# A change to a kernel

A Trainium2 kernel in raw Bass. Each change is traced through the code before it is run; then its result is given, and at the end why.

## The inputs

From the reference program:

~~~python
kernel_name = 'mk_conv_seq_d2_conv_nchw256_r2_a24d8c'
~~~

The reference program's inputs, by name, type and shape:

~~~text
x: float32 [8, 128, 32, 32]
L0_conv_theta_w: float32 [128, 128]
L0_conv_theta_b: float32 [128]
L0_conv_phi_w: float32 [128, 128]
L0_conv_phi_b: float32 [128]
L0_conv_g_w: float32 [128, 128]
L0_conv_g_b: float32 [128]
L0_conv_wz_w: float32 [128, 128]
L0_conv_wz_b: float32 [128]
L0_conv_w: float32 []
L1_conv_Wq: float32 [16, 128]
L1_conv_bq: float32 [16]
L1_conv_Wk: float32 [16, 128]
L1_conv_bk: float32 [16]
L1_conv_Wv: float32 [128, 128]
L1_conv_bv: float32 [128]
L1_conv_gamma: float32 []
L1_conv_Wf: float32 [128, 256]
L1_conv_bf: float32 [128]
~~~

## The kernel

This version passes the check below.

~~~python
from contextlib import ExitStack
import concourse.bass as bass
from concourse import mybir
B, C, N, CK = 8, 128, 1024, 16
P = 128
HALF = N // 2
TPB = HALF // P
KT = N // P
CPB = 4
ROW = 32
KROWS = 3 * ROW
BLOCKS = []
for _i in range(B + 2):
    if _i < B:
        BLOCKS.append((0, _i, 0))
    if 0 <= _i - 2:
        BLOCKS.append((1, _i - 2, 1))
    if _i < B:
        BLOCKS.append((0, _i, 1))
    if 0 <= _i - 1 < B:
        BLOCKS.append((1, _i - 1, 0))
UNITS = TPB * len(BLOCKS)
PERIOD = 16
LOOP_FROM, LOOP_TRIPS = 20, 5
LOOP_TO = LOOP_FROM + PERIOD * LOOP_TRIPS
LAST_STEP = UNITS + 7
def block_index(layer, b, h):
    return BLOCKS.index((layer, b, h))
def _schedule():
    at = {k: ([], []) for k in range(-1, LAST_STEP)}
    def put(k, when, *groups):
        at[k][when].extend(groups)
    put(-1, 0, ("theta", 0, 0), ("theta", 0, 1), ("phi", 0, 0), ("phi", 0, 1), ("setup", 0, 0))
    put(0, 0, ("g", 0, 0))
    put(1, 0, ("g", 0, 1))
    put(7, 1, ("theta", 1, 0), ("theta", 1, 1), ("phi", 1, 0), ("phi", 1, 1))
    put(10, 1, ("y", 0, 0))
    put(12, 0, ("z", 0, 0))
    put(13, 1, ("g", 1, 0), ("g", 1, 1))
    put(14, 1, ("y", 0, 1))
    put(15, 1, ("z", 0, 1), ("k", 0, 0), ("k", 0, 1), ("q", 0, 0))
    put(16, 0, ("theta", 2, 0), ("q", 0, 1))
    put(17, 0, ("theta", 2, 1), ("f", 0, 0))
    put(18, 0, ("phi", 2, 0), ("v", 0, 0))
    put(19, 0, ("phi", 2, 1), ("v", 0, 1), ("f", 0, 1))
    for i in range(2, B):
        k = LOOP_FROM + PERIOD * (i - 2)
        put(k, 0, ("y", i - 1, 0))
        put(k + 1, 1, ("z", i - 1, 0))
        put(k + 2, 0, ("g", i, 0))
        put(k + 3, 0, ("y", i - 1, 1), ("g", i, 1))
        put(k + 4, 1, ("z", i - 1, 1))
        put(k + 5, 0, ("r", i - 2, 0))
        put(k + 7, 1, ("k", i - 1, 0))
        put(k + 8, 0, ("k", i - 1, 1), ("q", i - 1, 0))
        put(k + 9, 0, ("f", i - 1, 0))
        put(k + 10, 0, ("q", i - 1, 1))
        if i + 1 < B:
            put(k + 11, 1, ("theta", i + 1, 0))
            put(k + 12, 0, ("theta", i + 1, 1), ("phi", i + 1, 0))
            put(k + 13, 0, ("phi", i + 1, 1))
        put(k + 13, 1, ("r", i - 2, 1))
        put(k + 14, 0, ("v", i - 1, 0))
        put(k + 15, 0, ("v", i - 1, 1), ("f", i - 1, 1))
    t = LOOP_FROM + PERIOD * (B - 2)
    put(t, 0, ("y", B - 1, 0))
    put(t + 1, 1, ("z", B - 1, 0))
    put(t + 2, 1, ("y", B - 1, 1))
    put(t + 3, 1, ("z", B - 1, 1), ("k", B - 1, 0), ("k", B - 1, 1), ("q", B - 1, 0))
    put(t + 4, 0, ("q", B - 1, 1))
    put(t + 5, 0, ("r", B - 2, 0))
    put(t + 7, 0, ("f", B - 1, 0))
    put(t + 8, 0, ("r", B - 2, 1))
    put(t + 9, 1, ("v", B - 1, 0), ("v", B - 1, 1))
    put(t + 11, 0, ("f", B - 1, 1))
    put(t + 12, 0, ("r", B - 1, 0))
    put(t + 16, 0, ("r", B - 1, 1))
    return at
SCHEDULE = _schedule()
ORDER = {}
for _k in range(-1, LAST_STEP):
    for _g in SCHEDULE[_k][0] + SCHEDULE[_k][1]:
        ORDER[_g] = len(ORDER)
GROUPS_PER_PERIOD = sum(len(SCHEDULE[k][0] + SCHEDULE[k][1]) for k in range(LOOP_FROM, LOOP_FROM + PERIOD))
SPLIT_X = {-1: 0, 2: 1, 14: 2, **{LOOP_FROM + PERIOD * (i - 2) + 9: i + 1 for i in range(2, B - 1)}}
KEEP_X = {-1: 0, 2: 1, **{LOOP_FROM + PERIOD * (i - 2) + 6: i for i in range(2, B)}}
LOAD_X = {-1: 0, 0: 1, 3: 2, **{LOOP_FROM + PERIOD * (i - 2) + 7: i + 1 for i in range(2, B - 1)}}
W_THETA, W_PHI, W_G, W_Z, W_F2, W_F1, W_V, W_Q = range(0, 8 * P, P)
W_K = W_Q + CK
W_COLS = 7 * P + 2 * CK
SPLIT_COLS = 5 * P
def build(nc, x, weights_t, columns, qk_bias, g_bias, gates, out):
    f32, f32r = mybir.dt.float32, mybir.dt.float32r
    ALU, ACT, AX = mybir.AluOpType, mybir.ActivationFunctionType, mybir.AxisListType
    with ExitStack() as ctx:
        def sb(name, shape, dt=f32):
            return ctx.enter_context(nc.sbuf_tensor(name, shape, dt))
        def sem(name):
            return ctx.enter_context(nc.semaphore(name))
        w_all = sb("w_all", [P, W_COLS])
        w_hi = sb("w_hi", [P, SPLIT_COLS], f32r)
        w_lo = sb("w_lo", [P, SPLIT_COLS], f32r)
        wqk = sb("wqk", [P, 2, 3, ROW])
        wqk_hi = sb("wqk_hi", [P, 2, KROWS], f32r)
        wqk_lo = sb("wqk_lo", [P, 2, KROWS], f32r)
        wv = sb("wv", [P, P])
        wv_hi = sb("wv_hi", [P, P], f32r)
        wv_lo = sb("wv_lo", [P, P], f32r)
        v_bias = sb("v_bias", [P, P])
        g_bias_rows = sb("g_bias_rows", [P, P])
        bv_cols = sb("bv_cols", [P, P])
        col = sb("col", [P, 5])
        qk_b = sb("qk_b", [P, 2])
        gate = sb("gate", [P, 2])
        keep = sb("keep", [P, 2])
        ident = sb("ident", [P, P])
        ones = sb("ones", [P, P])
        ones_r = sb("ones_r", [P, P], f32r)
        zero = sb("zero", [P, 1])
        warm = sb("warm", [P, 1])
        x_raw = sb("x_raw", [P, N])
        x_hi = sb("x_hi", [P, N], f32r)
        x_lo = sb("x_lo", [P, N], f32r)
        x_keep_0 = sb("x_keep_0", [P, N])
        x_keep = sb("x_keep", [P, N])
        theta_hi = sb("theta_hi", [P, N], f32r)
        theta_lo = sb("theta_lo", [P, N], f32r)
        phi_hi = sb("phi_hi", [P, N], f32r)
        phi_lo = sb("phi_lo", [P, N], f32r)
        g_full = sb("g_full", [P, HALF])
        g_hi = sb("g_hi", [P, N], f32r)
        g_lo = sb("g_lo", [P, N], f32r)
        v_full = sb("v_full", [P, HALF])
        v_hi = sb("v_hi", [P, N], f32r)
        v_lo = sb("v_lo", [P, N], f32r)
        q_op = sb("q_op", [KROWS, N], f32r)
        k_op = sb("k_op", [KROWS, N], f32r)
        probs = sb("probs", [P, 2, N])
        pt_hi = sb("pt_hi", [P, 2, KT, HALF], f32r)
        pt_lo = sb("pt_lo", [P, 2, KT, HALF], f32r)
        neg_max = sb("neg_max", [P, 4])
        row_sum = sb("row_sum", [P, 4, TPB])
        r_inv = sb("r_inv", [P, 4, TPB])
        r_hi = sb("r_hi", [P, TPB], f32r)
        r_lo = sb("r_lo", [P, TPB])
        diag_hi = sb("diag_hi", [P, HALF], f32r)
        diag_lo = sb("diag_lo", [P, HALF], f32r)
        r_rows = sb("r_rows", [P, HALF])
        ut = sb("ut", [P, 2, HALF])
        y_full = sb("y_full", [P, HALF])
        y_hi = sb("y_hi", [P, HALF], f32r)
        y_lo = sb("y_lo", [P, HALF], f32r)
        z_full = sb("z_full", [P, HALF])
        z_hi = sb("z_hi", [P, N], f32r)
        z_lo = sb("z_lo", [P, N], f32r)
        f_part = sb("f_part", [P, N])
        o_sb = sb("o_sb", [P, N])
        scores = ctx.enter_context(nc.psum_tensor("scores", [P, 2, N], f32))
        trans = ctx.enter_context(nc.psum_tensor("trans", [P, N], f32))
        accum = ctx.enter_context(nc.psum_tensor("accum", [P, HALF], f32))
        misc = ctx.enter_context(nc.psum_tensor("misc", [P, HALF], f32))
        weights_loaded = sem("weights_loaded")
        rest_loaded = sem("rest_loaded")
        small_loaded = sem("small_loaded")
        x_loaded = sem("x_loaded")
        ident_ready = sem("ident_ready")
        consts_ready = sem("consts_ready")
        zero_ready = sem("zero_ready")
        w_split = sem("w_split")
        wqk_made = sem("wqk_made")
        wqk_split = sem("wqk_split")
        setup_done = sem("setup_done")
        wv_split = sem("wv_split")
        x_split = sem("x_split")
        x_kept = sem("x_kept")
        scores_ready = sem("scores_ready")
        max_ready = sem("max_ready")
        probs_ready = sem("probs_ready")
        trans_ready = sem("trans_ready")
        pt_hi_ready = sem("pt_hi_ready")
        pt_lo_ready = sem("pt_lo_ready")
        pv_done = sem("pv_done")
        accum_drained = sem("accum_drained")
        r_inv_ready = sem("r_inv_ready")
        misc_ready = sem("misc_ready")
        misc_drained = sem("misc_drained")
        op_hi_ready = sem("op_hi_ready")
        r_split = sem("r_split")
        keep_made = sem("keep_made")
        diag_ready = sem("diag_ready")
        g_split = sem("g_split")
        v_split = sem("v_split")
        y_split = sem("y_split")
        z_split = sem("z_split")
        out_ready = sem("out_ready")
        stored = [sem("stored_0"), sem("stored_1")]
        def units(k, it):
            return k + 1 + PERIOD * it
        def banks(k, bank, it):
            return 2 * k + bank + 1 + 2 * PERIOD * it
        def blocks(gb, it):
            return gb + 1 + (PERIOD // TPB) * it
        def chunks(gb, c, it):
            return CPB * gb + c + 1 + PERIOD * it
        def groups(group, it):
            return ORDER[group] + 1 + GROUPS_PER_PERIOD * it
        def halves(b, h, it, each=1):
            return each * (2 * b + h + 1) + 2 * each * it
        def ops(kind, b, h, it):
            kinds = ("theta", "phi", "q", "k")
            before = [g for g in ORDER if g[0] in kinds and ORDER[g] <= ORDER[(kind, b, h)]]
            return len(before) + 8 * it
        def out_count(gb, it):
            return sum(1 for n in range(gb + 1) if BLOCKS[n][0] == 1) + 2 * it
        def cols(h):
            return slice(h * HALF, (h + 1) * HALF)
        def f(ap):
            return ap.bitcast(f32)
        def steps(engine, emit):
            for k in range(-1, LOOP_FROM):
                emit(k, 0)
            with engine.Fori(0, LOOP_TRIPS) as it:
                for k in range(LOOP_FROM, LOOP_FROM + PERIOD):
                    emit(k, it)
            for k in range(LOOP_TO, LAST_STEP):
                emit(k, 0)
        def slot(gb):
            layer, _, h = BLOCKS[gb]
            return 2 * layer + h
        def last_of_slot(gb):
            layer, b, h = BLOCKS[gb]
            return block_index(layer, b - 1, h) if b else gb - PERIOD // TPB
        def drained_block(k):
            gb, off = divmod(k - 10, TPB)
            return gb if off == 0 and 0 <= gb < len(BLOCKS) else None
        def summed_block(k):
            gb, off = divmod(k - 5, TPB)
            return gb if off == 0 and 0 <= gb < len(BLOCKS) else None
        block = ctx.enter_context(nc.Block())
        @block.sync
        def _(sp):
            sp.dma_start(x_raw[:, :], x[0]).then_inc(x_loaded, 16)
            sp.dma_start(col[:, :], columns).then_inc(small_loaded, 16)
            sp.dma_start(qk_b[:, :], qk_bias).then_inc(small_loaded, 16)
            sp.dma_start(gate[:, :], gates.partition_broadcast(P)).then_inc(small_loaded, 16)
            sp.dma_start(g_bias_rows[:, :], g_bias.partition_broadcast(P)).then_inc(small_loaded, 16)
            def emit(k, it):
                if k in LOAD_X and k >= 0:
                    b = LOAD_X[k]
                    sp.wait_ge(x_kept, b + it)
                    sp.dma_start(x_raw[:, :], x[b + it]).then_inc(x_loaded, 16)
                gb = drained_block(k)
                if gb is not None and BLOCKS[gb][0] == 1:
                    _, b, h = BLOCKS[gb]
                    sp.wait_ge(out_ready, out_count(gb, it))
                    sp.dma_start(out[b + it, :, cols(h)], o_sb[:, cols(h)]).then_inc(stored[h], 16)
            steps(sp, emit)
            for h in range(2):
                sp.wait_ge(stored[h], 16 * B)
        @block.tensor
        def _(pe):
            def three(dst, hi_l, lo_l, hi_r, lo_r):
                nc.tensor.matmul(dst, hi_l, hi_r, start=True, stop=False)
                nc.tensor.matmul(dst, hi_l, lo_r, start=False, stop=False)
                return nc.tensor.matmul(dst, lo_l, hi_r, start=False, stop=True)
            def unit_scores(k, it):
                layer, b, h = BLOCKS[k // TPB]
                t = k % TPB
                if k >= 2:
                    pe.wait_ge(probs_ready, units(k - 2, it))
                if t == 0 and layer == 0:
                    pe.wait_ge(misc_drained, groups(("phi", b, 1), it))
                if t == 0 and layer == 1:
                    pe.wait_ge(misc_drained, groups(("q", b, 0) if h == 0 else ("q", b, 1), it))
                for half in range(2):
                    dst = scores[:, k % 2, cols(half)]
                    if layer == 0:
                        queries = slice(TPB * h + t, N, KT)
                        last = three(dst, theta_hi[:, queries], theta_lo[:, queries],
                                     phi_hi[:, cols(half)], phi_lo[:, cols(half)])
                    else:
                        q0 = h * HALF + t * P
                        last = nc.tensor.matmul(dst, q_op[:, q0:q0 + P], k_op[:, cols(half)], start=True, stop=True)
                last.then_inc(scores_ready, 1)
            def unit_transposes(k, it):
                pe.wait_ge(probs_ready, units(k, it))
                for bank in range(2):
                    if k >= 1:
                        pe.wait_ge(pt_lo_ready, banks(k - 1, bank, it))
                    for n in range(4 * bank, 4 * bank + 4):
                        last = nc.tensor.transpose(trans[:, n * P:(n + 1) * P], probs[:, k % 2, n * P:(n + 1) * P],
                                                   ident[:, :])
                    last.then_inc(trans_ready, 1)
            def value_chunk(gb, c, it):
                layer, b, h = BLOCKS[gb]
                hi, lo = (g_hi, g_lo) if layer == 0 else (v_hi, v_lo)
                if c == 0:
                    pe.wait_ge(pt_lo_ready, banks(TPB * gb + TPB - 1, 1, it))
                    pe.wait_ge(g_split if layer == 0 else v_split, halves(b, 1, it, 2))
                    if gb:
                        pe.wait_ge(accum_drained, blocks(gb - 1, it))
                for n in range(2 * c, 2 * c + 2):
                    tile = slice(n * P, (n + 1) * P)
                    p_hi, p_lo = pt_hi[:, gb % 2, n, :], pt_lo[:, gb % 2, n, :]
                    nc.tensor.matmul(accum[:, :], hi[:, tile], p_hi, start=(n == 0), stop=False)
                    nc.tensor.matmul(accum[:, :], hi[:, tile], p_lo, start=False, stop=False)
                    last = nc.tensor.matmul(accum[:, :], lo[:, tile], p_hi, start=False, stop=(n == KT - 1))
                last.then_inc(pv_done, 1)
            def small(group, it):
                kind, b, h = group
                if ORDER[group]:
                    pe.wait_ge(misc_drained, ORDER[group] + GROUPS_PER_PERIOD * it)
                if kind in ("theta", "phi"):
                    w0 = W_THETA if kind == "theta" else W_PHI
                    pe.wait_ge(x_split, 2 * (b + 1) + 2 * it)
                    last = three(misc[:, :], w_hi[:, w0:w0 + P], w_lo[:, w0:w0 + P], x_hi[:, cols(h)], x_lo[:, cols(h)])
                elif kind in ("g", "v"):
                    if kind == "g":
                        pe.wait_ge(x_split, 2 * (b + 1) + 2 * it)
                        m_hi, m_lo, r_h, r_l = x_hi, x_lo, w_hi[:, W_G:W_G + P], w_lo[:, W_G:W_G + P]
                    else:
                        pe.wait_ge(z_split, halves(b, h, it, 2))
                        m_hi, m_lo, r_h, r_l = z_hi, z_lo, wv_hi[:, :], wv_lo[:, :]
                    for n in range(4):
                        tile = slice(h * HALF + n * P, h * HALF + (n + 1) * P)
                        last = three(misc[:, n * P:(n + 1) * P], m_hi[:, tile], m_lo[:, tile], r_h, r_l)
                elif kind == "y":
                    pe.wait_ge(accum_drained, blocks(block_index(0, b, h), it))
                    for n in range(4):
                        last = nc.tensor.transpose(misc[:, n * P:(n + 1) * P], ut[:, h, n * P:(n + 1) * P], ident[:, :])
                elif kind == "z":
                    pe.wait_ge(y_split, halves(b, h, it, 2))
                    last = three(misc[:, :], w_hi[:, W_Z:W_Z + P], w_lo[:, W_Z:W_Z + P], y_hi[:, :], y_lo[:, :])
                elif kind in ("q", "k"):
                    i = 0 if kind == "q" else 1
                    pe.wait_ge(z_split, halves(b, h, it, 2))
                    last = three(misc[0:KROWS, :], wqk_hi[:, i, :], wqk_lo[:, i, :], z_hi[:, cols(h)], z_lo[:, cols(h)])
                elif kind == "f":
                    last = three(misc[:, :], w_hi[:, W_F2:W_F2 + P], w_lo[:, W_F2:W_F2 + P],
                                 z_hi[:, cols(h)], z_lo[:, cols(h)])
                elif kind == "r":
                    pe.wait_ge(diag_ready, 2 * out_count(block_index(1, b, h), it))
                    nc.tensor.matmul(misc[:, :], ones_r[:, :], diag_hi[:, :], start=True, stop=False)
                    last = nc.tensor.matmul(misc[:, :], ones_r[:, :], diag_lo[:, :], start=False, stop=True)
                else:
                    pe.wait_ge(consts_ready, 4)
                    nc.tensor.matmul(misc[:, 0:P], w_all[:, W_V:W_V + P], w_all[:, W_F1:W_F1 + P], start=True, stop=True)
                    last = nc.tensor.matmul(misc[:, P:2 * P], bv_cols[:, :], w_all[:, W_F1:W_F1 + P],
                                            start=True, stop=True)
                last.then_inc(misc_ready, 1)
            pe.wait_ge(w_split, 2)
            def emit(k, it):
                if 0 <= k < UNITS:
                    unit_scores(k, it)
                if k == 0:
                    pe.wait_ge(w_split, 4)
                    pe.wait_ge(ident_ready, 2)
                if k == 15:
                    pe.wait_ge(wqk_split, 2)
                if k == 18:
                    pe.wait_ge(wv_split, 2)
                before, after = SCHEDULE[k]
                for group in before:
                    small(group, it)
                gb, c = divmod(k - 6, CPB)
                if 0 <= gb < len(BLOCKS):
                    value_chunk(gb, c, it)
                for group in after:
                    small(group, it)
                if 0 <= k - 1 < UNITS:
                    unit_transposes(k - 1, it)
            steps(pe, emit)
        @block.scalar
        def _(act):
            act.dma_start(w_all[:, 0:2 * P], weights_t[:, 0:2 * P]).then_inc(weights_loaded, 16)
            act.dma_start(w_all[:, 2 * P:W_COLS], weights_t[:, 2 * P:W_COLS]).then_inc(rest_loaded, 16)
            act.wait_ge(consts_ready, 1)
            nc.scalar.activation(warm[:, :], ones[:, 0:1], ACT.Exp)
            act.wait_ge(small_loaded, 64)
            def unit_exp(k, it):
                gb, t = divmod(k, TPB)
                act.wait_ge(max_ready, units(k, it))
                if k >= 2:
                    act.wait_ge(trans_ready, banks(k - 2, 1, it))
                if t == 0 and gb >= 5:
                    act.wait_ge(r_inv_ready, blocks(last_of_slot(gb), it))
                nc.scalar.activation(probs[:, k % 2, :], scores[:, k % 2, :], ACT.Exp, bias=neg_max[:, k % 4:k % 4 + 1],
                                     accum_out=row_sum[:, slot(gb), t:t + 1]).then_inc(probs_ready, 1)
            def unit_hi(k, it):
                gb, t = divmod(k, TPB)
                for bank in range(2):
                    act.wait_ge(trans_ready, banks(k, bank, it))
                    if t == 0 and bank == 0 and gb >= 2:
                        act.wait_ge(pv_done, chunks(gb - 2, CPB - 1, it))
                    nc.scalar.activation(pt_hi[:, gb % 2, 4 * bank:4 * bank + 4, t * P:(t + 1) * P],
                                         trans[:, cols(bank)].rearrange("p (n q) -> p n q", n=4),
                                         ACT.Copy).then_inc(pt_hi_ready, 1)
            def small(group, it):
                kind, b, h = group
                if kind not in ("theta", "phi", "q", "k", "f", "r"):
                    return
                act.wait_ge(misc_ready, groups(group, it))
                if kind in ("theta", "phi"):
                    dst, c = (theta_hi, 0) if kind == "theta" else (phi_hi, 1)
                    nc.scalar.activation(dst[:, cols(h)], misc[:, :], ACT.Identity,
                                         bias=col[:, c:c + 1]).then_inc(op_hi_ready, 1)
                elif kind in ("q", "k"):
                    dst, c = (q_op, 0) if kind == "q" else (k_op, 1)
                    nc.scalar.activation(dst[:, cols(h)], misc[0:KROWS, :], ACT.Identity,
                                         bias=qk_b[0:KROWS, c:c + 1]).then_inc(op_hi_ready, 1)
                elif kind == "f":
                    if b > 0:
                        act.wait_ge(out_ready, out_count(block_index(1, b - 1, h), it))
                    nc.scalar.activation(f_part[:, cols(h)], misc[:, :], ACT.Identity,
                                         bias=col[:, 4:5]).then_inc(misc_drained, 1)
                else:
                    nc.scalar.activation(r_rows[:, :], misc[:, :], ACT.Copy).then_inc(misc_drained, 1)
            def keep_x(b, it):
                act.wait_ge(x_split, 2 * b + 2 + 2 * it)
                if b >= 2:
                    act.wait_ge(misc_drained, groups(("z", b - 1, 1), it))
                dst = x_keep_0 if b == 0 else x_keep
                nc.scalar.activation(dst[:, :], x_raw[:, :], ACT.Identity, scale=keep[:, 0:1],
                                     bias=keep[:, 1:2]).then_inc(x_kept, 1)
            def emit(k, it):
                gb = drained_block(k)
                if gb is not None and BLOCKS[gb][0] == 0:
                    _, b, h = BLOCKS[gb]
                    act.wait_ge(pv_done, chunks(gb, CPB - 1, it))
                    if b > 0:
                        act.wait_ge(misc_ready, groups(("y", b - 1, h), it))
                    nc.scalar.activation(ut[:, h, :], accum[:, :], ACT.Copy).then_inc(accum_drained, 1)
                if 0 <= k - 2 < UNITS:
                    unit_hi(k - 2, it)
                if 0 <= k - 1 < UNITS:
                    unit_exp(k - 1, it)
                for group in SCHEDULE[k][0] + SCHEDULE[k][1]:
                    small(group, it)
                if k in KEEP_X:
                    if k < 0:
                        act.wait_ge(keep_made, 2)
                    keep_x(KEEP_X[k], it)
            steps(act, emit)
        @block.vector
        def _(dve):
            nc.vector.memset(ones[:, :], 1.0).then_inc(consts_ready, 1)
            nc.vector.memset(ones_r[:, :].bitcast(f32), 1.0).then_inc(consts_ready, 1)
            nc.vector.memset(wqk[:, :, :, :], 0.0).then_inc(wqk_made, 1)
            dve.wait_ge(weights_loaded, 16)
            nc.vector.tensor_copy(w_hi[:, 0:2 * P], w_all[:, 0:2 * P]).then_inc(w_split, 1)
            dve.wait_ge(w_split, 1)
            nc.vector.tensor_tensor(w_lo[:, 0:2 * P], w_all[:, 0:2 * P], f(w_hi[:, 0:2 * P]),
                                    ALU.subtract).then_inc(w_split, 1)
            dve.wait_ge(small_loaded, 64)
            def late_setup():
                rest = slice(2 * P, SPLIT_COLS)
                dve.wait_ge(rest_loaded, 16)
                nc.vector.tensor_copy(w_hi[:, rest], w_all[:, rest]).then_inc(w_split, 1)
                dve.wait_ge(w_split, 3)
                nc.vector.tensor_tensor(w_lo[:, rest], w_all[:, rest], f(w_hi[:, rest]),
                                        ALU.subtract).then_inc(w_split, 1)
                dve.wait_ge(consts_ready, 2)
                nc.vector.tensor_scalar(bv_cols[:, :], ones[:, :], col[:, 3:4], None, ALU.mult).then_inc(consts_ready, 1)
                nc.vector.tensor_scalar(qk_b[:, 0:1], qk_b[:, 0:1], CK ** -0.5, None, ALU.mult).then_inc(consts_ready, 1)
                dve.wait_ge(wqk_made, 1)
                for i, (w0, scale) in enumerate(((W_Q, CK ** -0.5), (W_K, 1.0))):
                    for n in range(3):
                        nc.vector.tensor_scalar(wqk[:, i, n, 0:CK], w_all[:, w0:w0 + CK], scale, None,
                                                ALU.mult).then_inc(wqk_made, 1)
                dve.wait_ge(wqk_made, 7)
                flat = wqk[:, :, :, :].rearrange("p i n c -> p i (n c)")
                nc.vector.tensor_copy(wqk_hi[:, :, :], flat).then_inc(wqk_split, 1)
                dve.wait_ge(wqk_split, 1)
                nc.vector.tensor_tensor(wqk_lo[:, :, :], flat, f(wqk_hi[:, :, :]), ALU.subtract).then_inc(wqk_split, 1)
            def unit_max(k, it):
                dve.wait_ge(scores_ready, units(k, it))
                if k >= 4:
                    dve.wait_ge(probs_ready, units(k - 4, it))
                nc.vector.tensor_reduce(neg_max[:, k % 4:k % 4 + 1], scores[:, k % 2, :], AX.X, ALU.max,
                                        negate=True).then_inc(max_ready, 1)
            def unit_lo(k, it):
                gb, t = divmod(k, TPB)
                for bank in range(2):
                    dve.wait_ge(pt_hi_ready, banks(k, bank, it))
                    if t == 0 and bank == 0 and gb >= 2:
                        dve.wait_ge(pv_done, chunks(gb - 2, CPB - 1, it))
                    at = (slice(None), gb % 2, slice(4 * bank, 4 * bank + 4), slice(t * P, (t + 1) * P))
                    nc.vector.tensor_tensor(pt_lo[at], trans[:, cols(bank)].rearrange("p (n q) -> p n q", n=4),
                                            f(pt_hi[at]), ALU.subtract).then_inc(pt_lo_ready, 1)
            def small(group, it):
                kind, b, h = group
                if kind in ("f", "r"):
                    return
                if kind in ("theta", "phi", "q", "k"):
                    dve.wait_ge(op_hi_ready, ops(kind, b, h, it))
                    if kind in ("theta", "phi"):
                        (hi, lo), c = ((theta_hi, theta_lo), 0) if kind == "theta" else ((phi_hi, phi_lo), 1)
                        nc.vector.scalar_tensor_tensor(lo[:, cols(h)], misc[:, :], col[:, c:c + 1], f(hi[:, cols(h)]),
                                                       ALU.add, ALU.subtract).then_inc(misc_drained, 1)
                    else:
                        dst, c, r0 = (q_op, 0, ROW) if kind == "q" else (k_op, 1, 2 * ROW)
                        rows = slice(r0, r0 + ROW)
                        nc.vector.scalar_tensor_tensor(dst[rows, cols(h)], misc[rows, :], qk_b[rows, c:c + 1],
                                                       f(dst[rows, cols(h)]), ALU.add,
                                                       ALU.subtract).then_inc(misc_drained, 1)
                    return
                dve.wait_ge(misc_ready, groups(group, it))
                four = misc[:, :].rearrange("p (n c) -> p n c", n=4)
                if kind in ("g", "v"):
                    full, bias, split = (g_full, g_bias_rows, g_split) if kind == "g" else (v_full, v_bias, v_split)
                    if 2 * b + h:
                        dve.wait_ge(split, halves(b, h, it, 2) - 2)
                    if kind == "v" and (b, h) == (0, 0):
                        dve.wait_ge(setup_done, 1)
                    nc.vector.tensor_tensor(full[:, :].rearrange("p (n c) -> p n c", n=4), four,
                                            bias[:, :].unsqueeze(1).broadcast_to([P, 4, P]),
                                            ALU.add).then_inc(misc_drained, 1)
                elif kind == "y":
                    if 2 * b + h:
                        dve.wait_ge(y_split, halves(b, h, it, 2) - 2)
                    gb = block_index(0, b, h)
                    dve.wait_ge(r_inv_ready, blocks(gb, it))
                    nc.vector.tensor_tensor(y_full[:, :].rearrange("p (n c) -> p n c", n=4), four,
                                            r_inv[:, slot(gb), :].unsqueeze(2).broadcast_to([P, 4, P]),
                                            ALU.mult).then_inc(misc_drained, 1)
                elif kind == "z":
                    if 2 * b + h:
                        dve.wait_ge(z_split, halves(b, h, it, 2) - 2)
                    dve.wait_ge(x_kept, b + 1 + it)
                    keep_of = x_keep_0 if b == 0 else x_keep
                    nc.vector.scalar_tensor_tensor(z_full[:, :], misc[:, :], gate[:, 0:1], keep_of[:, cols(h)],
                                                   ALU.mult, ALU.add).then_inc(misc_drained, 1)
                else:
                    nc.vector.tensor_scalar(v_bias[:, :], misc[:, P:2 * P], gate[:, 1:2], None,
                                            ALU.mult).then_inc(setup_done, 1)
                    nc.vector.tensor_scalar(wv[:, :], misc[:, 0:P], gate[:, 1:2], None,
                                            ALU.mult).then_inc(misc_drained, 1)
                    dve.wait_ge(misc_drained, groups(group, it))
                    nc.vector.tensor_copy(wv_hi[:, :], wv[:, :]).then_inc(wv_split, 1)
                    dve.wait_ge(wv_split, 1)
                    nc.vector.tensor_tensor(wv_lo[:, :], wv[:, :], f(wv_hi[:, :]), ALU.subtract).then_inc(wv_split, 1)
            def emit(k, it):
                gb = drained_block(k)
                if gb is not None and BLOCKS[gb][0] == 1:
                    _, b, h = BLOCKS[gb]
                    dve.wait_ge(pv_done, chunks(gb, CPB - 1, it))
                    dve.wait_ge(misc_drained, groups(("r", b, h), it))
                    if b > 0:
                        dve.wait_ge(stored[h], 16 * b + 16 * it)
                    nc.vector.tensor_tensor(o_sb[:, cols(h)], accum[:, :], r_rows[:, :],
                                            ALU.mult).then_inc(accum_drained, 1)
                gb = summed_block(k)
                if gb is not None:
                    dve.wait_ge(probs_ready, units(TPB * gb + TPB - 1, it))
                    nc.vector.reciprocal(r_inv[:, slot(gb), :], row_sum[:, slot(gb), :]).then_inc(r_inv_ready, 1)
                if 0 <= k - 2 < UNITS:
                    unit_lo(k - 2, it)
                for n, group in enumerate(SCHEDULE[k][0]):
                    if group[0] == "setup":
                        late_setup()
                    small(group, it)
                if 0 <= k < UNITS:
                    unit_max(k, it)
                for group in SCHEDULE[k][1]:
                    small(group, it)
            steps(dve, emit)
        @block.gpsimd
        def _(pool):
            nc.gpsimd.memset(zero[:, :], 0.0).then_inc(zero_ready, 1)
            nc.gpsimd.memset(ident[:, :], 0.0).then_inc(ident_ready, 1)
            pool.wait_ge(zero_ready, 1)
            pool.wait_ge(small_loaded, 64)
            def round_to(hi, full):
                return nc.gpsimd.tensor_tensor(hi, full, zero[:, :].broadcast_to([P, full.shape[1]]), ALU.add)
            def split_x(b, it):
                pool.wait_ge(x_loaded, 16 * (b + 1) + 16 * it)
                if b > 0:
                    pool.wait_ge(misc_ready, groups(("g", b - 1, 1), it))
                round_to(x_hi[:, :], x_raw[:, :]).then_inc(x_split, 1)
                pool.wait_ge(x_split, 2 * b + 1 + 2 * it)
                nc.gpsimd.tensor_tensor(x_lo[:, :], x_raw[:, :], f(x_hi[:, :]), ALU.subtract).then_inc(x_split, 1)
            def parts(full, hi, lo, done, count):
                round_to(hi, full).then_inc(done, 1)
                pool.wait_ge(done, count - 1)
                nc.gpsimd.tensor_tensor(lo, full, f(hi), ALU.subtract).then_inc(done, 1)
            def small(group, it):
                kind, b, h = group
                if kind not in ("g", "v", "y", "z"):
                    return
                pool.wait_ge(misc_drained, groups(group, it))
                if kind == "g":
                    if b > 0:
                        pool.wait_ge(pv_done, chunks(block_index(0, b - 1, 1), CPB - 1, it))
                    parts(g_full[:, :], g_hi[:, cols(h)], g_lo[:, cols(h)], g_split, halves(b, h, it, 2))
                elif kind == "v":
                    if b > 0:
                        pool.wait_ge(pv_done, chunks(block_index(1, b - 1, 1), CPB - 1, it))
                    parts(v_full[:, :], v_hi[:, cols(h)], v_lo[:, cols(h)], v_split, halves(b, h, it, 2))
                elif kind == "y":
                    if 2 * b + h:
                        last = ("z", b, 0) if h else ("z", b - 1, 1)
                        pool.wait_ge(misc_ready, groups(last, it))
                    parts(y_full[:, :], y_hi[:, :], y_lo[:, :], y_split, halves(b, h, it, 2))
                else:
                    if b > 0:
                        pool.wait_ge(misc_ready, groups(("f", b - 1, 1), it))
                    parts(z_full[:, :], z_hi[:, cols(h)], z_lo[:, cols(h)], z_split, halves(b, h, it, 2))
            def emit(k, it):
                if k in SPLIT_X:
                    split_x(SPLIT_X[k], it)
                if k == -1:
                    pool.wait_ge(ident_ready, 1)
                    nc.gpsimd.affine_select(out=ident[:, :], in_=ident[:, :], compare_op=ALU.not_equal, fill=1.0, base=0,
                                            pattern=[[-1, P]], channel_multiplier=1).then_inc(ident_ready, 1)
                    nc.gpsimd.tensor_scalar(keep[:, 0:1], gate[:, 0:1], -1.0, 1.0, ALU.mult, ALU.add).then_inc(keep_made, 1)
                    nc.gpsimd.tensor_tensor(keep[:, 1:2], gate[:, 0:1], col[:, 2:3], ALU.mult).then_inc(keep_made, 1)
                gb = summed_block(k - 1)
                if gb is not None and BLOCKS[gb][0] == 1:
                    _, b, h = BLOCKS[gb]
                    n = out_count(gb, 0)
                    pool.wait_ge(r_inv_ready, blocks(gb, it))
                    if n > 1 or not isinstance(it, int):
                        last = ORDER["r", b, 0] if h else ORDER["r", b - 1, 1] if b else ORDER["r", b, 1] - GROUPS_PER_PERIOD
                        pool.wait_ge(misc_ready, last + 1 + GROUPS_PER_PERIOD * it)
                    round_to(r_hi[:, :], r_inv[:, slot(gb), :]).then_inc(r_split, 1)
                    pool.wait_ge(r_split, 2 * n - 1 + 4 * it)
                    nc.gpsimd.tensor_tensor(r_lo[:, :], r_inv[:, slot(gb), :], f(r_hi[:, :]), ALU.subtract).then_inc(r_split, 1)
                    pool.wait_ge(r_split, 2 * n + 4 * it)
                    eye = ident[:, :].unsqueeze(1).broadcast_to([P, TPB, P])
                    for diag, r in ((diag_hi, f(r_hi[:, :])), (diag_lo, r_lo[:, :])):
                        nc.gpsimd.tensor_tensor(diag[:, :].rearrange("p (n q) -> p n q", n=TPB), eye,
                                                r.unsqueeze(2).broadcast_to([P, TPB, P]), ALU.mult).then_inc(diag_ready, 1)
                for group in SCHEDULE[k][0] + SCHEDULE[k][1]:
                    small(group, it)
                gb = drained_block(k)
                if gb is not None and BLOCKS[gb][0] == 1:
                    _, b, h = BLOCKS[gb]
                    pool.wait_ge(accum_drained, blocks(gb, it))
                    pool.wait_ge(misc_drained, groups(("f", b, h), it))
                    nc.gpsimd.tensor_tensor(o_sb[:, cols(h)], o_sb[:, cols(h)], f_part[:, cols(h)],
                                            ALU.add).then_inc(out_ready, 1)
            steps(pool, emit)
def kernel(x, L0_conv_theta_w, L0_conv_theta_b, L0_conv_phi_w, L0_conv_phi_b, L0_conv_g_w, L0_conv_g_b,
           L0_conv_wz_w, L0_conv_wz_b, L0_conv_w, L1_conv_Wq, L1_conv_bq, L1_conv_Wk, L1_conv_bk, L1_conv_Wv,
           L1_conv_bv, L1_conv_gamma, L1_conv_Wf, L1_conv_bf):
    import numpy as np
    import concourse.bacc as bacc
    from concourse.bass_utils import run_bass_kernel_spmd
    def a(v):
        return np.asarray(v)
    f1, f2 = a(L1_conv_Wf)[:, :C], a(L1_conv_Wf)[:, C:]
    qk = np.zeros((P, 2), np.float32)
    for n in range(3):
        qk[ROW * n:ROW * n + CK, 0] = a(L1_conv_bq)
        qk[ROW * n:ROW * n + CK, 1] = a(L1_conv_bk)
    arrays = {
        "x": np.ascontiguousarray(a(x).reshape(B, C, N)),
        "weights_t": np.ascontiguousarray(np.concatenate(
            [a(L0_conv_theta_w).T, a(L0_conv_phi_w).T, a(L0_conv_g_w).T, a(L0_conv_wz_w).T, f2.T, f1.T,
             a(L1_conv_Wv), a(L1_conv_Wq).T, a(L1_conv_Wk).T], axis=1)),
        "columns": np.ascontiguousarray(np.stack(
            [a(L0_conv_theta_b), a(L0_conv_phi_b), a(L0_conv_wz_b), a(L1_conv_bv), a(L1_conv_bf)], axis=1)),
        "qk_bias": qk,
        "g_bias": np.ascontiguousarray(a(L0_conv_g_b)),
        "gates": np.stack([a(L0_conv_w), a(L1_conv_gamma)]),
    }
    nc = bacc.Bacc("TRN2", target_bir_lowering=False, num_devices=1)
    args = [nc.dram_tensor(f"{name}_dram", v.shape, mybir.dt.from_np(v.dtype), kind="ExternalInput").ap()
            for name, v in arrays.items()]
    out = nc.dram_tensor("out_dram", (B, C, N), mybir.dt.float32, kind="ExternalOutput").ap()
    build(nc, *args, out)
    r = run_bass_kernel_spmd(nc, [{f"{name}_dram": v for name, v in arrays.items()}], core_ids=[0])
    return r.results[0]["out_dram"].reshape(B, C, 32, 32)
~~~

## The check

Each version is built for the chip and then run in the instruction-level simulator with its race detector on. The run must end, and the outputs must be finite and agree with the reference within bounds. A version can fail by a data race, a semaphore race, a deadlock, NaN or inf, wrong values, a read of memory that it has not written, or a refusal by the build. The simulator fills memory that was never written with NaN and refuses most reads of bytes that still belong to an earlier tile.

## Change 1, to the kernel above

~~~diff
--- before.py
+++ after.py
@@ -42,28 +42,33 @@
     put(16, 0, ("theta", 2, 0), ("q", 0, 1))
     put(17, 0, ("theta", 2, 1), ("f", 0, 0))
     put(18, 0, ("phi", 2, 0), ("v", 0, 0))
-    put(19, 0, ("phi", 2, 1), ("v", 0, 1), ("f", 0, 1))
+    put(19, 0, ("phi", 2, 1), ("v", 0, 1))
     for i in range(2, B):
         k = LOOP_FROM + PERIOD * (i - 2)
         put(k, 0, ("y", i - 1, 0))
+        put(k + 1, 0, ("f", i - 2, 1))
         put(k + 1, 1, ("z", i - 1, 0))
         put(k + 2, 0, ("g", i, 0))
-        put(k + 3, 0, ("y", i - 1, 1), ("g", i, 1))
+        put(k + 2, 1, ("y", i - 1, 1))
+        put(k + 3, 1, ("g", i, 1))
         put(k + 4, 1, ("z", i - 1, 1))
         put(k + 5, 0, ("r", i - 2, 0))
+        put(k + 6, 0, ("q", i - 1, 0))
+        put(k + 7, 0, ("f", i - 1, 0))
         put(k + 7, 1, ("k", i - 1, 0))
-        put(k + 8, 0, ("k", i - 1, 1), ("q", i - 1, 0))
-        put(k + 9, 0, ("f", i - 1, 0))
-        put(k + 10, 0, ("q", i - 1, 1))
+        put(k + 8, 1, ("k", i - 1, 1))
+        put(k + 9, 1, ("q", i - 1, 1))
+        put(k + 10, 1, ("r", i - 2, 1))
         if i + 1 < B:
             put(k + 11, 1, ("theta", i + 1, 0))
-            put(k + 12, 0, ("theta", i + 1, 1), ("phi", i + 1, 0))
-            put(k + 13, 0, ("phi", i + 1, 1))
-        put(k + 13, 1, ("r", i - 2, 1))
-        put(k + 14, 0, ("v", i - 1, 0))
-        put(k + 15, 0, ("v", i - 1, 1), ("f", i - 1, 1))
+            put(k + 12, 1, ("theta", i + 1, 1))
+            put(k + 13, 0, ("phi", i + 1, 0))
+            put(k + 13, 1, ("phi", i + 1, 1))
+        put(k + 14, 1, ("v", i - 1, 0))
+        put(k + 15, 1, ("v", i - 1, 1))
     t = LOOP_FROM + PERIOD * (B - 2)
     put(t, 0, ("y", B - 1, 0))
+    put(t + 1, 0, ("f", B - 2, 1))
     put(t + 1, 1, ("z", B - 1, 0))
     put(t + 2, 1, ("y", B - 1, 1))
     put(t + 3, 1, ("z", B - 1, 1), ("k", B - 1, 0), ("k", B - 1, 1), ("q", B - 1, 0))
@@ -81,6 +86,7 @@
 for _k in range(-1, LAST_STEP):
     for _g in SCHEDULE[_k][0] + SCHEDULE[_k][1]:
         ORDER[_g] = len(ORDER)
+LOOP_GROUPS = sum(len(SCHEDULE[k][0] + SCHEDULE[k][1]) for k in range(-1, LOOP_FROM))
 GROUPS_PER_PERIOD = sum(len(SCHEDULE[k][0] + SCHEDULE[k][1]) for k in range(LOOP_FROM, LOOP_FROM + PERIOD))
 SPLIT_X = {-1: 0, 2: 1, 14: 2, **{LOOP_FROM + PERIOD * (i - 2) + 9: i + 1 for i in range(2, B - 1)}}
 KEEP_X = {-1: 0, 2: 1, **{LOOP_FROM + PERIOD * (i - 2) + 6: i for i in range(2, B)}}
@@ -127,6 +133,7 @@
         theta_lo = sb("theta_lo", [P, N], f32r)
         phi_hi = sb("phi_hi", [P, N], f32r)
         phi_lo = sb("phi_lo", [P, N], f32r)
+        proj_full = sb("proj_full", [P, 2, HALF])
         g_full = sb("g_full", [P, HALF])
         g_hi = sb("g_hi", [P, N], f32r)
         g_lo = sb("g_lo", [P, N], f32r)
@@ -185,6 +192,7 @@
         misc_ready = sem("misc_ready")
         misc_drained = sem("misc_drained")
         op_hi_ready = sem("op_hi_ready")
+        proj_split = sem("proj_split")
         r_split = sem("r_split")
         keep_made = sem("keep_made")
         diag_ready = sem("diag_ready")
@@ -203,13 +211,18 @@
         def chunks(gb, c, it):
             return CPB * gb + c + 1 + PERIOD * it
         def groups(group, it):
-            return ORDER[group] + 1 + GROUPS_PER_PERIOD * it
+            n = ORDER[group]
+            if not isinstance(it, int) and n < LOOP_GROUPS:
+                kind, b, h = group
+                n = max(n, ORDER[kind, b + 1, h] - GROUPS_PER_PERIOD)
+            return n + 1 + GROUPS_PER_PERIOD * it
         def halves(b, h, it, each=1):
             return each * (2 * b + h + 1) + 2 * each * it
         def ops(kind, b, h, it):
-            kinds = ("theta", "phi", "q", "k")
-            before = [g for g in ORDER if g[0] in kinds and ORDER[g] <= ORDER[(kind, b, h)]]
-            return len(before) + 8 * it
+            before = [g for g in ORDER if g[0] in ("q", "k") and ORDER[g] <= ORDER[(kind, b, h)]]
+            return len(before) + 4 * it
+        def projection(kind, b, h, it):
+            return 8 * b + 4 * (kind == "phi") + 2 * h + 2 + 8 * it
         def out_count(gb, it):
             return sum(1 for n in range(gb + 1) if BLOCKS[n][0] == 1) + 2 * it
         def cols(h):
@@ -269,7 +282,7 @@
                 if k >= 2:
                     pe.wait_ge(probs_ready, units(k - 2, it))
                 if t == 0 and layer == 0:
-                    pe.wait_ge(misc_drained, groups(("phi", b, 1), it))
+                    pe.wait_ge(proj_split, projection("phi", b, 1, it))
                 if t == 0 and layer == 1:
                     pe.wait_ge(misc_drained, groups(("q", b, 0) if h == 0 else ("q", b, 1), it))
                 for half in range(2):
@@ -401,9 +414,11 @@
                     return
                 act.wait_ge(misc_ready, groups(group, it))
                 if kind in ("theta", "phi"):
-                    dst, c = (theta_hi, 0) if kind == "theta" else (phi_hi, 1)
-                    nc.scalar.activation(dst[:, cols(h)], misc[:, :], ACT.Identity,
-                                         bias=col[:, c:c + 1]).then_inc(op_hi_ready, 1)
+                    c = 0 if kind == "theta" else 1
+                    if projection(kind, b, h, 0) > 4:
+                        act.wait_ge(proj_split, projection(kind, b, h, it) - 4)
+                    nc.scalar.activation(proj_full[:, h, :], misc[:, :], ACT.Identity,
+                                         bias=col[:, c:c + 1]).then_inc(misc_drained, 1)
                 elif kind in ("q", "k"):
                     dst, c = (q_op, 0) if kind == "q" else (k_op, 1)
                     nc.scalar.activation(dst[:, cols(h)], misc[0:KROWS, :], ACT.Identity,
@@ -489,20 +504,15 @@
                                             f(pt_hi[at]), ALU.subtract).then_inc(pt_lo_ready, 1)
             def small(group, it):
                 kind, b, h = group
-                if kind in ("f", "r"):
+                if kind in ("theta", "phi", "f", "r"):
                     return
-                if kind in ("theta", "phi", "q", "k"):
+                if kind in ("q", "k"):
                     dve.wait_ge(op_hi_ready, ops(kind, b, h, it))
-                    if kind in ("theta", "phi"):
-                        (hi, lo), c = ((theta_hi, theta_lo), 0) if kind == "theta" else ((phi_hi, phi_lo), 1)
-                        nc.vector.scalar_tensor_tensor(lo[:, cols(h)], misc[:, :], col[:, c:c + 1], f(hi[:, cols(h)]),
-                                                       ALU.add, ALU.subtract).then_inc(misc_drained, 1)
-                    else:
-                        dst, c, r0 = (q_op, 0, ROW) if kind == "q" else (k_op, 1, 2 * ROW)
-                        rows = slice(r0, r0 + ROW)
-                        nc.vector.scalar_tensor_tensor(dst[rows, cols(h)], misc[rows, :], qk_b[rows, c:c + 1],
-                                                       f(dst[rows, cols(h)]), ALU.add,
-                                                       ALU.subtract).then_inc(misc_drained, 1)
+                    dst, c, r0 = (q_op, 0, ROW) if kind == "q" else (k_op, 1, 2 * ROW)
+                    rows = slice(r0, r0 + ROW)
+                    nc.vector.scalar_tensor_tensor(dst[rows, cols(h)], misc[rows, :], qk_b[rows, c:c + 1],
+                                                   f(dst[rows, cols(h)]), ALU.add,
+                                                   ALU.subtract).then_inc(misc_drained, 1)
                     return
                 dve.wait_ge(misc_ready, groups(group, it))
                 four = misc[:, :].rearrange("p (n c) -> p n c", n=4)
@@ -585,9 +595,13 @@
                 nc.gpsimd.tensor_tensor(lo, full, f(hi), ALU.subtract).then_inc(done, 1)
             def small(group, it):
                 kind, b, h = group
-                if kind not in ("g", "v", "y", "z"):
+                if kind not in ("theta", "phi", "g", "v", "y", "z"):
                     return
                 pool.wait_ge(misc_drained, groups(group, it))
+                if kind in ("theta", "phi"):
+                    hi, lo = (theta_hi, theta_lo) if kind == "theta" else (phi_hi, phi_lo)
+                    parts(proj_full[:, h, :], hi[:, cols(h)], lo[:, cols(h)], proj_split, projection(kind, b, h, it))
+                    return
                 if kind == "g":
                     if b > 0:
                         pool.wait_ge(pv_done, chunks(block_index(0, b - 1, 1), CPB - 1, it))
@@ -603,7 +617,8 @@
                     parts(y_full[:, :], y_hi[:, :], y_lo[:, :], y_split, halves(b, h, it, 2))
                 else:
                     if b > 0:
-                        pool.wait_ge(misc_ready, groups(("f", b - 1, 1), it))
+                        last = ("f", b - 1, 1) if h else ("v", b - 1, 0)
+                        pool.wait_ge(misc_ready, groups(last, it))
                     parts(z_full[:, :], z_hi[:, cols(h)], z_lo[:, cols(h)], z_split, halves(b, h, it, 2))
             def emit(k, it):
                 if k in SPLIT_X:
~~~

### Trace

1. The hunks, in the diff's order.
 - Schedule: `f(i-2,1)` moves to k+1. `y(i-1,1)`, `g(i,1)`, `q`, `k`, `r(i-2,1)`, theta, phi and `v` shift, and the tail gains `f(B-2,1)`.
 - `LOOP_GROUPS` is a new constant.
 - `proj_full` is a new SBUF tensor [P, 2, HALF], and `proj_split` a new semaphore.
 - `groups()` takes a maximum for prologue groups used with a loop register. `ops()` counts only q and k. `projection()` is new.
 - PE scores of layer 0 wait on `proj_split`.
 - ACT drains theta and phi into `proj_full` and increments `misc_drained`. DVE drops them. Pool splits them into `theta_hi/lo` and `phi_hi/lo`.
 - The pool's z wait becomes `("f", b-1, 1) if h else ("v", b-1, 0)`.

2. Orders. The prologue holds 5+1+1+4+1+1+2+1+4+2+2+2+2 = 28 groups, so `LOOP_GROUPS` = 28. One period, from ORDER 28: y10 28, f01 29, z10 30, g20 31, y11 32, g21 33, z11 34, r00 35, q10 36, f10 37, k10 38, k11 39, q11 40, r01 41, theta 42, 43, phi 44, 45, v10 46, v11 47. That makes 20, one per group kind and half. Trip counts then line up.

3. `groups()` maximum. v(0,0) is 25 and v(1,0)-20 = 26, so the z wait at step 21 on trip 0 is `misc_ready` >= 27, phi(2,1), issued at step 19. y(0,1) gives max(15, 12) = 15, which over-waits by trip 1: 36, already reached long before step 38. q(0,1): max(21, 20) = 21. None waits on a future group.

4. `proj_split`. `8 * b + 4 * (kind == "phi") + 2 * h + 2` gives 2, 4, 6, 8 for b=0, in issue order theta0, theta1, phi0, phi1. ACT's write of `proj_full[:, h, :]` waits for the count minus 4: phi(0,0) waits for 2 (theta(0,0) both parts), theta(3,0) waits for 22 (phi(2,0)). The same half is therefore read before being overwritten. Pool waits `misc_drained` before reading it. Scores of (0,3,0) at step 36 wait for 32, phi(3,1) split at step 33. Last trip: 24+8*4 = 56 at step 84, b=6: 48+8 = 56. Closed.

5. Does Pool overwrite `theta_hi` while PE still reads it? theta(3,0) is in the "after" list of step 31, behind unit 31, the last of block (0,2,1). Matmuls finish in program order, as the Trainium skill's TensorE page states, so `misc_ready`, then `misc_drained`, then Pool is an ordered chain. Operands: GpSimd touches only SBUF here; ACT reads PSUM. Legal.

6. q and k. Of the q and k groups, the waits of the scores of (1,1,0) at step 32 name only q(1,0), which now comes before k(1,0) and k(1,1). Is `k_op` ready? PE's theta(3,0) at step 31 waits `misc_drained` >= 42, covering k at 38 and 39. Overwriting: k(1,0) is issued after unit 27, the last of (1,0,1). q(1,0) at step 26 writes cols(0) while (1,0,1) reads cols(1). `ops` gives q(1,0) = 5, k 6, 7, q(1,1) 8. Closed.

7. r(0,1) at step 30. Pool makes its diag at step 30 (`summed_block(29)` = 6) before its small groups. Reuse of `r_rows`: block 4 is multiplied by DVE at step 26, and PE's chunk (5,0) waits `accum_drained` >= 5 before the r matmul. Closed, with no cycle: DVE's reciprocal at step 29 needs only probs of unit 27.

8. z reuse. Readers of `z_hi` cols(0) are k, q, f and v of half 0; v(b-1,0) at k+14 is the last of them. Readers of cols(1) end with f(b-1,1) at k+1, before z at k+4. Closed.

9. f(·,1) now sits inside the loop as `("f", 0, 1)`, from `put(k + 1, 0, ("f", i - 2, 1))` at i=2. ACT's code is
 `if b > 0: act.wait_ge(out_ready, out_count(block_index(1, b - 1, h), it))`
 followed by the write `f_part[:, cols(h)]`. The test is in Python, on b=0, and the loop body is emitted once. So the wait is absent on every trip, while on trip it the group stands for f(it,1). Previously the loop's half-1 group was `("f", 1, 1)`, with b=1, and the wait was emitted. f(1,0) still has it.

10. Does anything else order the reuse? Take trip 1, written as unrolled steps. ACT writes f(1,1) into `f_part[:, cols(1)]` at step 37. The previous content f(0,1) is read by Pool at step 34, `drained_block` gb 6 = (1,0,1): `tensor_tensor(o_sb..., f_part[:, cols(h)]...)`, incrementing `out_ready`.
 - `out_ready` is waited on by SP and by ACT's f groups. f(1,0) at step 27 waits only for count 1; this read gives count 2. SP's store feeds `stored[1]`, next waited on by DVE for the following half-1 block at step 50.
 - Later Pool increments might cover it. v(1,1) at step 35 feeds `v_split`, read by PE at chunk (8,0), step 38. y(2,0) at step 36 feeds `y_split`, read by PE's z(2,0), in the "after" list of step 37, behind f(1,1).
 - Earlier waits: scores at step 36 wait `proj_split` 32, which Pool gives at step 33. DVE's v(1,1) waits `v_split` for v(1,0), which Pool does at step 34 before the add. DVE's y(2,0) waits for y(1,1). All precede the add.
 - `misc_drained` before f(1,1) comes from DVE's y(2,0), with no Pool add behind it. ACT's exp of unit 36 waits on `max_ready`, `trans_ready` and `r_inv_ready`, from DVE and PE.
 No chain from the read to the write exists.

11. The remaining f waits: the tail's f(6,1) has b=6 and f(7,1) has b=7, so both keep the wait. Pool's add for (1,0,1) waits `misc_drained` for f(0,1), so the read-after-write side holds. Trips 1 to 4 are exposed.

12. Weighing: counts, proj buffer, q/k order, z and r reuse close, and no cycle appears. The one fault is the write-after-read on `f_part[:, cols(1)]`, ACT against Pool, from trip 1. The missing order holds on every schedule, even if the timing usually places the Pool add first. The forecast is that the race detector reports this as a data race.

Verdict before the run: it fails with a data race (chance of passing: 5 in 100).

### Result

The version failed with a data race.

~~~text
RaceCondition: Single-core race (core 0)
WRITE(f_part) without proper synchronization with prior op READ(f_part) which is Pool instruction #94, but this WRITE is only synchronized with Pool instructions through #93.
Prior Instruction I-4230 :  PL TensorTensor wait:S[misc_drained]>=R[Pool_tmp_4149] out=[dt.float32@o_sb_set+512:[[1024, 128], [1, 512]]] in=[dt.float32@o_sb_set+512:[[1024, 128], [1, 512]], dt.float32@f_part_set+512:[[1024, 128], [1, 512]]] op=AluOpType.add  update:S[out_ready]++1
Current Instruction I-2548 : ACT Activation wait:S[misc_ready]>=R[Activation_tmp_2545] out=[dt.float32@f_part_set+512:[[1024, 128], [1, 512]]] in=[dt.float32@misc_set:[[512, 128], [1, 512]], dt.float32@col_set+4:[[5, 128], [1, 1]], 1, 0] func=ActivationFunctionType.Identity  update:S[misc_drained]++1
~~~

## Trying a fix

Steps 9 to 11 found this. The WRITE is ACT's f(1,1) into `f_part[:, cols(1)]`; Pool instruction #94, updating `out_ready`, is the unordered READ. ACT is ordered only through #93. A repair can emit the missing `out_ready` wait whenever `it` is a register, even with b = 0.

~~~diff
--- before.py
+++ after.py
@@ -425,6 +425,6 @@
                                          bias=qk_b[0:KROWS, c:c + 1]).then_inc(op_hi_ready, 1)
                 elif kind == "f":
-                    if b > 0:
-                        act.wait_ge(out_ready, out_count(block_index(1, b - 1, h), it))
+                    if b > 0 or not isinstance(it, int):
+                        act.wait_ge(out_ready, out_count(block_index(1, b, h), it) - 2)
                     nc.scalar.activation(f_part[:, cols(h)], misc[:, :], ACT.Identity,
                                          bias=col[:, 4:5]).then_inc(misc_drained, 1)
~~~

For ("f", 0, 1) the count becomes 2 * it: zero on trip 0 and 2 on trip 1, exactly Pool's add for (1,0,1). Groups with b above 0 keep their counts. Pool's add belongs to step 34 and ACT's write to step 37, and that add needs nothing later, so no cycle is expected. A wait for zero from a register is the new form. A second fault hidden behind the first remains the larger risk. Chance of passing: 88 in 100.

The patched version passed the check.

The pass confirms that the added wait orders the reuse and that no fault hid behind it in this check; the patched version was not run on a chip. The `out_ready` wait is the direct repair, not the only possible one: any chain to ACT's write that starts at that Pool add or at the increment of a later Pool compute instruction would also order the reuse. The patch cures the fault and keeps the whole change, giving up only the unsafe overlap of ACT's write with Pool's add. DVE's `stored[h]` wait has the same `if b > 0:` guard and is likewise missing in the loop; there the later `x_raw` load on SP's queue likely supplies the order. Emitting that wait too was not tried.

## Why change 1 failed

The deciding rule comes from the code and the check's message: reusing `f_part` needs a wait, direct or through a chain, that reaches the reader's own increment or a later one of Pool. Before the change the loop's half-1 group was `("f", 1, 1)`, whose b=1 kept the `out_ready` wait. On a chip (not run) a late Pool add could read the next batch's values: the Trainium skill's overview calls unsynchronised access to one memory a real hazard.

The trace in hindsight. Steps 9 and 10 decided it: the Python `b > 0` test drops the wait from the one emitted body, and no other chain orders the read before the write. Step 10 errs in one aside: DVE does not wait on `stored[1]` at step 50, because the loop builds that block from (1,0,1) and `if b > 0:` drops that wait as well; in half 1 it is first emitted at step 114. This only removes one more order. Step 11's list is incomplete: the unrolled f(5,1) at step 101 also lies outside the loop, and with b=5 it keeps its wait. Step 2's 28 and 20, and step 4's 32 and 56, recount. The result confirms the buffer, half and engine pair, and the patched version keeps the `proj_full` path.

To carry over. When rescheduling moves a group into a loop whose body is emitted once, re-evaluate each Python guard such as `if b > 0` with the index that the body is built from. Under a bare `if b > 0`, a group of index 0 there drops its reuse wait on all trips.
